# A change to a kernel

A Trainium2 kernel in raw Bass. Each change is traced through the code before it is run; then its result is given, and at the end why.

## The inputs

From the reference program:

~~~python
kernel_name = 'mk_conv_seq_d1_conv_nchw256_3f3193'
_drawn_inputs = setup_inputs
def setup_inputs(seed: int = 0):
    np.random.seed(seed)
    _w = jnp.asarray
    def _rec_inputs():
        import jax
        import jax.numpy as jnp
        _gk = jax.random.key(seed)
        x = -0.0002023 + 1 * jax.random.normal(jax.random.fold_in(_gk, 1), (32, 256, 28, 28), jnp.float32)
        return x
    x = _rec_inputs()
    def _L0_conv_setup():
        import jax, jax.numpy as jnp
        import numpy as np
        KH = KW = 9
        PAD = KH // 2
        NUM_LEVELS = 2
        ANG_LEVELS = 6
        FACBASE = 2
        NBINS = NUM_LEVELS * ANG_LEVELS
        BH, BW = (4, 3)
        EPS = 1e-05
        DN = ('NCHW', 'OIHW', 'NCHW')
        def _logpolar_masks():
            masks = np.zeros((NBINS, 1, KH, KW), np.float32)
            cy, cx = (KH // 2, KW // 2)
            two_pi = 2.0 * np.pi
            for i in range(KH):
                for j in range(KW):
                    dy, dx = (i - cy, j - cx)
                    r = np.hypot(dy, dx)
                    if r < 1.0:
                        continue
                    lev = int(np.floor(np.log(r) / np.log(FACBASE)))
                    lev = min(max(lev, 0), NUM_LEVELS - 1)
                    th = np.arctan2(dy, dx) % two_pi
                    ang = min(int(th / (two_pi / ANG_LEVELS)), ANG_LEVELS - 1)
                    masks[lev * ANG_LEVELS + ang, 0, i, j] = 1.0
            cnt = masks.sum(axis=(1, 2, 3), keepdims=True)
            return masks / np.maximum(cnt, 1.0)
        _MASKS = _logpolar_masks()
        def log_pooling(x):
            B, C, H, W = x.shape
            k = jnp.asarray(_MASKS, dtype=x.dtype)
            y = jax.lax.conv_general_dilated(x.reshape(B * C, 1, H, W), k, (1, 1), [(PAD, PAD), (PAD, PAD)], dimension_numbers=DN)
            y = y.reshape(B, C, BH, BW, H, W)
            y = y.transpose(0, 1, 4, 2, 5, 3)
            return y.reshape(B, C, BH * H, BW * W)
        key = jax.random.key(seed)
        ks = jax.random.split(key, 4)
        B, C, H, W = (32, 256, 28, 28)
        return {'x': jax.random.normal(ks[0], (B, C, H, W), jnp.float32), 'w_conv1': jax.random.normal(ks[1], (C, C, BH, BW), jnp.float32) * 0.02, 'w_center': jax.random.normal(ks[2], (C, C, 1, 1), jnp.float32) * 0.05, 'b_center': jax.random.normal(ks[3], (C,), jnp.float32) * 0.01, 'gamma': jnp.ones((C,), jnp.float32), 'beta': jnp.zeros((C,), jnp.float32)}
    _L0_conv_all = _L0_conv_setup()
    _L0_conv_in = {k: v for k, v in _L0_conv_all.items() if k in ('w_conv1', 'w_center', 'b_center', 'gamma', 'beta', )}
    del _L0_conv_all
    return {
        "x": x,
        "L0_conv_w_conv1": _L0_conv_in["w_conv1"],
        "L0_conv_w_center": _L0_conv_in["w_center"],
        "L0_conv_b_center": _L0_conv_in["b_center"],
        "L0_conv_gamma": _L0_conv_in["gamma"],
        "L0_conv_beta": _L0_conv_in["beta"],
    }
def setup_inputs(seed=0):
    import zlib
    import numpy as np
    out = dict(_drawn_inputs(seed))
    spreads = {'L0_conv_gamma': (1.0, 0.2), 'L0_conv_beta': (0.0, 0.1)}
    factors = {}
    for name, (base, spread) in spreads.items():
        noise = np.random.default_rng([zlib.crc32(name.encode()), seed]).standard_normal(out[name].shape)
        drawn = base * np.exp(spread * noise) if base else spread * noise
        out[name] = jnp.asarray(drawn.astype(out[name].dtype))
    for name, factor in factors.items():
        out[name] = (out[name] * factor).astype(out[name].dtype)
    return out
~~~

## The kernel

This version passes the check below. Parts that the changes do not touch are left out, as marked.

~~~python
from contextlib import ExitStack
import concourse.bass as bass
import numpy as np
from concourse import mybir
def conv_bn_relu_program(nc, x, x_wide, w_raw, w_side, b_center, gamma, beta, out, y_dram):
    F32 = mybir.dt.float32
    F32R = mybir.dt.float32r
    ALU = mybir.AluOpType
    ACT = mybir.ActivationFunctionType
    AXIS_X = mybir.AxisListType.X
    IMAGES, P, CH, W, H = x.shape
    EDGE, RIM = 2, 4
    TALL_PITCH = H + 2 * RIM
    CHANNELS = P * CH
    HW = H * W
    U = W // 2
    HALF = U * H
    EPS = 1e-5
    SHORTER = HALF - U
    TALL = H + 2
    RAW_A, RAW_C, RAW_D, RAW_F, RAW_MID, RAW_OUTER = 0, 1, 2, 3, 4, 7
    RAW = 13
    TAP_M1, TAP_M2, TAP_C, TAP_D, TAP_F, TAP_A, TAP_OUTER = 0, 3, 6, 7, 8, 9, 10
    TAPS = 16
    INNER_TAPS = TAP_OUTER
    GROUPS = [(TAP_M1, TAP_C, None, 0.25), (TAP_C, TAP_D, RAW_C, 1.0), (TAP_D, TAP_F, RAW_D, 0.5),
# ... lines 27 to 29 left out
    M_GROUP, INNER_GROUPS, FIRST_OUTER_GROUP = 1, 5, 6
    PAIRS = 3
    PAIR_PLACES = [[(1, 0), (0, 0)], [(1, 0), (0, 0)], [(0, 2), (0, 0)]]
    PAIR_SHAPE = [(U - 1, H), (U - 1, H), (U, H - 2)]
    HALF_PLANE = (U - 1) * H
    assert HALF_PLANE == U * (H - 2)
    PAIR = 4 * HALF_PLANE
    ROW3_H, ROW3V_H = H + 4, H + 5
    EDGES = 4
    ROW3_AT, ROW3V_AT = 3, 2
    ROW2_H = ENDS_H = TALL_PITCH
    X_PAD = (W + 2) * H
    BANK = 512
    MBANK = 2 * CH
    ctx = ExitStack()
    with ctx:
        def sb(name, size, dt=F32):
            return ctx.enter_context(nc.sbuf_tensor(name, [P, size], dt))
        def sem(name):
            return ctx.enter_context(nc.semaphore(name))
        def view(buf, first, *dims):
            whole = buf[:, :]
            return bass.AP(whole.tensor, whole.offset + first, [list(whole.ap[0]), *map(list, dims)])
        start_of, end_of, used = {}, {}, [0]
        with ExitStack() as phase1:
            def reused(name, size, dt=F32):
                size = -(-size // 8) * 8
                start_of[name] = used[0]
                used[0] += size
                end_of[name] = used[0]
                return phase1.enter_context(nc.sbuf_tensor(name, [P, size], dt))
            w_stage = reused("w_stage", CH * RAW * CHANNELS)
            spare = reused("spare", 10 * CH * HW - CH * RAW * CHANNELS)
            w_first = reused("w_first", 2 * INNER_TAPS * CHANNELS, F32R)
            w_first_outer = reused("w_first_outer", 2 * (TAPS - INNER_TAPS) * CHANNELS, F32R)
            d03 = reused("d03", ROW3_H * (W + 3) + EDGES)
            row2 = reused("row2", (W + 3) * ROW2_H)
            ends = reused("ends", W * ENDS_H)
            INNER = 6 * HALF
            inner_split = reused("inner_split", 2 * INNER, F32R)
            w_inner = reused("w_inner", 2 * INNER_TAPS * CHANNELS, F32R)
            pooled_split = reused("pooled_split", PAIRS * 2 * PAIR, F32R)
            w_outer = reused("w_outer", 2 * (TAPS - INNER_TAPS) * CHANNELS, F32R)
        PLACE = CH * HW
        PART = 16 * PLACE
# ... lines 75 to 77 left out
        def reused_view(first, *dims):
            if first < PART:
                return view(phase2, first, *dims)
            return view(phase2_rest, first - PART, *dims)
# ... lines 82 to 85 left out
        INNER_LOW = start_of["inner_split"] + INNER
        POOLED_LOW = start_of["pooled_split"] + PAIR
        def row3(first, *dims):
            return view(d03, ROW3_AT + first, *dims)
        def row3v(first, *dims):
            return reused_view(start_of["pooled_split"] + ROW3V_AT + first, *dims)
        def d_edges():
            return view(d03, 0, (TALL, 2 * U), (TALL - 1, 2))
        def row3v_edges():
            return row3v(-ROW3V_AT, (ROW3V_H, W + 3), (1, EDGES))
        def w_part(c, lo, tap):
            if tap < INNER_TAPS:
                return (w_first, w_inner)[c], (lo * INNER_TAPS + tap) * CHANNELS
            return (w_first_outer, w_outer)[c], (lo * (TAPS - INNER_TAPS) + tap - INNER_TAPS) * CHANNELS
        def w_sums(c, first, n):
            return view((y_stage, spare)[c], first * CHANNELS, (1, n * CHANNELS))
        SIDES = 3
        ALL_LO = len(GROUPS) + INNER_GROUPS
        def outer_weights(g):
            a, b = (t - INNER_TAPS for t in GROUPS[g][:2])
            n = (1, (b - a) * CHANNELS)
            return (view(w_outer, a * CHANNELS, n),
                    view(w_outer, (TAPS - INNER_TAPS + a) * CHANNELS, n),
                    view(spare, (6 + a) * CHANNELS, n))
        def first_middle(m, first, *dims):
            return view(spare, 12 * CHANNELS + m * CH * HW + first, *dims)
        LAST = IMAGES - 1
        PLACES = used[0] // PLACE
        SLOTS = 1 + PLACES // 2
        assert IMAGES % SLOTS == 0
        ROUNDS = IMAGES // SLOTS
        def places_within(name):
            return end_of[name] // PLACE
        AFTER_STAGE = places_within("spare")
        AFTER_FIRST_INNER = places_within("w_first")
        AFTER_FIRST = places_within("w_first_outer")
        AFTER_SUMS = places_within("ends")
        AFTER_INNER = places_within("w_inner")
        AFTER_PAIR = (start_of["pooled_split"] + 2 * 2 * PAIR) // PLACE
        ALL_PLACES = 2 * (SLOTS - 1)
        def tail_image(round_, d):
            turn = SLOTS * round_ + d
            return {0: LAST, 1: LAST - 1, LAST: 0}.get(turn, turn - 1)
        def y_place(image, first, *dims):
            if isinstance(image, int) and image == LAST - 1:
                return view(phase2, first, *dims)
            return view(y_stage, first, *dims)
        def y_slot(d):
            return y_stage[:, :] if d == 0 else reused_view(2 * (d - 1) * PLACE, (1, PLACE))
        def x_slot(d, o):
            if d == 0:
                return view(x_pad, o * X_PAD + 2 * H, (1, HW))
            return reused_view((2 * d - 1) * PLACE + o * HW, (1, HW))
        def x_slot_whole(d):
            if d == 0:
                return view(x_pad, 2 * H, (X_PAD, CH), (1, HW))
            return reused_view((2 * d - 1) * PLACE, (HW, CH), (1, HW))
# ... lines 143 to 154 left out
        bn_scale = sb("bn_scale", CH)
        bn_shift = sb("bn_shift", CH)
        acc = ctx.enter_context(nc.psum_tensor("acc", [P, 8 * BANK], F32))
        params_loaded = sem("params_loaded")
        w_loaded = [[sem(f"w_loaded{c}{part}") for part in range(2)] for c in range(CH)]
        w_sides_ready = sem("w_sides_ready")
        w_sums_ready = sem("w_sums_ready")
        w_moved = sem("w_moved")
        w_hi_ready = sem("w_hi_ready")
        w_lo_ready = sem("w_lo_ready")
        w_outer_hi_ready = sem("w_outer_hi_ready")
        w_outer_begun = sem("w_outer_begun")
        w_outer_lo_ready = [sem(f"w_outer_lo_ready{k}") for k in range(2)]
        zeroed = sem("zeroed")
        warmed_up = sem("warmed_up")
        x_loaded = [sem(f"x_loaded{c}") for c in range(CH)]
        d_ready = sem("d_ready")
        v_ready = sem("v_ready")
        inner_hi_ready = sem("inner_hi_ready")
        inner_lo_ready = sem("inner_lo_ready")
        row2_begun = sem("row2_begun")
        row2_ready = sem("row2_ready")
        ends_begun = sem("ends_begun")
        sum_turns = sem("sum_turns")
        row3_ready = sem("row3_ready")
# ... lines 180 to 207 left out
        WARM_UP = 70
        KINDS = 2
        MOMENTS = KINDS * CH
        FREE = 1
        def wait_from_one(engine, semaphore, count):
            if isinstance(count, int) and count <= 0:
                return
            engine.wait_ge(semaphore, count)
        block = ctx.enter_context(nc.Block())
        ZEROED = 9
        @block.gpsimd
        def _(pool):
# ... lines 220 to 227 left out
            def add_from(image, c, buf, first_column, n_columns):
                return pool.dma_start(view(buf, 0, (1, n_columns * TALL_PITCH)),
                                      x_wide[bass.ds(image, 1), :, c, bass.ds(
                                          (first_column + EDGE) * TALL_PITCH, n_columns * TALL_PITCH)]
                                      .rearrange("n p f -> p (n f)"), accum_op=ALU.add)
            def wait_first(semaphore, count):
                pool.wait_ge(semaphore, count)
                nc.gpsimd.sem_inc(sum_turns, 1)
            def image_sums(image):
                for c in range(CH):
                    s = CH * image + c
                    wait_first(row2_begun, s + 1)
                    add_from(image, c, row2, -1, W + 3).then_inc(row2_ready, 16)
                    wait_first(ends_begun, s + 1)
                    add_from(image, c, ends, 2, W).then_inc(ends_ready, 16)
                    if isinstance(image, int) and image == 0:
                        (sum_weights, low_outer_weights)[c]()
                    if isinstance(image, int) and image == 1 and c == 0:
                        add_first_middle()
            def sum_weights():
                pool.dma_start(w_sums(1, 3, 3), w_side[:, 0, :]).then_inc(w_sides_ready, 16)
                for k in range(1, SIDES):
                    wait_first(w_sides_ready, 16 * k)
                    pool.dma_start(w_sums(1, 3, 3), w_side[:, k, :], accum_op=ALU.add).then_inc(w_sides_ready, 16)
            def low_outer_weights():
                for g in range(INNER_GROUPS, len(GROUPS)):
                    high, low, whole = outer_weights(g)
                    wait_first(w_outer_begun, g - INNER_GROUPS + 1)
                    pool.dma_start(low.bitcast(F32), whole, accum_op=ALU.add).then_inc(w_outer_lo_ready[g - INNER_GROUPS], 16)
            def add_first_middle():
                wait_first(y_ready, CH + FREE)
                wait_first(first_spread, 1)
                for m in range(2):
                    if m > 0:
                        wait_first(first_added, 16 * m)
                    pool.dma_start(y_stage[:, :], first_middle(m, 0, (1, CH * HW)), accum_op=ALU.add)\
                        .then_inc(first_added, 16)
            image_sums(0)
            image_sums(1)
            with pool.Fori(2, IMAGES) as image:
                image_sums(image)
            for round_ in range(1, ROUNDS):
                for d in range(SLOTS):
                    pool.wait_ge(stored[d], 16 * round_)
                    pool.dma_start(x_slot_whole(d), x[tail_image(round_, d)].rearrange("p c w h -> p c (w h)"))\
                        .then_inc(tail_x_loaded[d], 16)
        @block.sync
        def _(sp):
            def load_x(image, c):
                sp.dma_start(view(x_pad, c * X_PAD + 2 * H, (1, HW)),
                             x[bass.ds(image, 1), :, c].rearrange("n p w h -> p (n w h)"))\
                    .then_inc(x_loaded[c], 16)
            def load_weights(c, part):
                first, end = ((0, RAW_OUTER), (RAW_OUTER, RAW))[part]
                sp.dma_start(view(w_stage, (c * RAW + first) * CHANNELS, (1, (end - first) * CHANNELS)),
                             w_raw[:, c, first:end, :].rearrange("p k o -> p (k o)"))\
                    .then_inc(w_loaded[c][part], 16)
            def image_steps(image, first=False, last=False):
                for c in range(CH):
                    if not last:
                        sp.wait_ge(row3_ready, CH * image + c + 1)
                        sp.wait_ge(v_ready, CH * image + c + 1)
                        sp.wait_ge(ends_begun, CH * image + c + 1)
                        load_x(image + 1, c)
                    if c == 0 and not first and not last:
                        sp.wait_ge(y_ready, CH * image + FREE)
                        sp.dma_start(y_dram[bass.ds(image - 1, 1)].rearrange("n p f -> p (n f)"),
                                     y_stage[:, :]).then_inc(y_saved, 16)
            def load_tail_y(round_, d):
                sp.dma_start(y_slot(d), y_dram[tail_image(round_, d)]).then_inc(tail_loaded[d], 16)
            def load_tail_x(round_, d):
                sp.dma_start(x_slot_whole(d), x[tail_image(round_, d)].rearrange("p c w h -> p c (w h)"))\
                    .then_inc(tail_loaded[d], 16)
            def load_places(first, end):
                for k in range(max(first, 1), min(end, ALL_PLACES)):
                    (load_tail_x if k % 2 else load_tail_y)(0, 1 + k // 2)
            load_x(0, 0)
            load_weights(0, 0)
            sp.wait_ge(row2_ready, 16)
            load_weights(0, 1)
            load_x(0, 1)
            load_weights(1, 0)
            load_weights(1, 1)
            for dst, src in ((bias, b_center), (gam, gamma), (bet, beta)):
                sp.dma_start(dst[:, :], src).then_inc(params_loaded, 16)
            image_steps(0, first=True)
            sp.wait_ge(first_added, 32)
            with sp.Fori(1, LAST - 2) as image:
                image_steps(image)
            image_steps(LAST - 2)
            sp.wait_ge(w_lo_ready, ALL_LO)
            for k in range(2):
                sp.wait_ge(w_outer_lo_ready[k], 16)
            sp.wait_ge(y_saved, 16 * (LAST - 3))
            load_places(1, 2)
            image_steps(LAST - 1)
            load_places(2, 9)
            image_steps(LAST, last=True)
            sp.wait_ge(y_saved, 16 * (LAST - 1))
            load_places(9, AFTER_STAGE)
            sp.wait_ge(inner_done, CH * IMAGES - 1)
            load_places(AFTER_STAGE, AFTER_FIRST_INNER)
            sp.wait_ge(pooled_done, PAIRS * (CH * IMAGES - 1))
            load_places(AFTER_FIRST_INNER, AFTER_FIRST)
# ... lines 332 to 347 left out
        def _(act):
            def split_weights(c, groups):
                for g in groups:
                    a, b, raw, factor = GROUPS[g]
                    if raw is None:
                        act.wait_ge(w_sums_ready, c + 1)
                        source = w_sums(c, 0, b - a)
                    else:
                        act.wait_ge(w_loaded[c][raw >= RAW_OUTER], 16)
                        source = view(w_stage, (c * RAW + raw) * CHANNELS, (1, (b - a) * CHANNELS))
                    dst, at = w_part(c, 0, a)
                    nc.scalar.activation(view(dst, at, (1, (b - a) * CHANNELS)), source, ACT.Copy,
                                         scale=factor).then_inc(w_hi_ready, 1)
            def begin_outer_weights(g):
                a, b, raw, factor = GROUPS[g]
                high, low, whole = outer_weights(g)
                source = view(w_stage, (RAW + raw) * CHANNELS, (1, (b - a) * CHANNELS))
                act.wait_ge(w_loaded[1][1], 16)
                nc.scalar.activation(high, source, ACT.Copy, scale=factor).then_inc(w_outer_hi_ready, 1)
                nc.scalar.activation(whole, source, ACT.Copy, scale=factor)
                act.wait_ge(w_outer_hi_ready, g - INNER_GROUPS + 1)
                nc.scalar.activation(low, high.bitcast(F32), ACT.Copy, scale=-1.0).then_inc(w_outer_begun, 1)
            def split_inner(s):
                act.wait_ge(v_ready, s + 1)
                nc.scalar.activation(view(inner_split, 0, (1, SD)), reused_view(INNER_LOW, (1, SD)), ACT.Copy)\
                    .then_inc(inner_hi_ready, 1)
                nc.scalar.activation(view(inner_split, SD, (HALF, 2), (H, U), (1, H)),
                                     view(d03, 2, (U * TALL - 2, 2), (TALL, U), (1, H)), ACT.Copy)\
                    .then_inc(inner_hi_ready, 1)
            def begin_sum(image, c, buf, n_columns, begun):
                act.wait_ge(x_loaded[c], 16 * (image + 1))
                nc.scalar.activation(view(buf, RIM, (TALL_PITCH, n_columns), (1, H)),
                                     view(x_pad, c * X_PAD, (H, n_columns), (1, H)), ACT.Copy).then_inc(begun, 1)
            def begin_row2(image, c):
                begin_sum(image, c, row2, W + 3, row2_begun)
            def begin_ends(image, c):
                begin_sum(image, c, ends, W, ends_begun)
            def split_pooled(s, j):
                act.wait_ge(pooled_ready, PAIRS * s + j + 1)
                nc.scalar.activation(view(pooled_split, 2 * j * PAIR, (1, PAIR)),
                                     reused_view(POOLED_LOW + 2 * j * PAIR, (1, PAIR)), ACT.Copy)\
                    .then_inc(pooled_hi_ready, 1)
            def copy_middle(image):
                act.wait_ge(m_done, image + 1)
                wait_from_one(act, y_measured, MOMENTS * image)
                if isinstance(image, int) and image == LAST:
                    act.wait_ge(y_saved, 16 * (LAST - 1))
                else:
                    wait_from_one(act, y_saved, 16 * image)
                for m in range(2):
                    nc.scalar.activation(y_place(image, m * H, (HW, CH), (2 * H, U), (1, H)),
                                         view(acc, (MBANK + CH * m) * BANK, (BANK, CH), (1, U), (U, H)), ACT.Copy)\
                        .then_inc(m_copied, 1)
            def copy_first_middle():
                act.wait_ge(m_done, 1)
                for m in range(2):
                    nc.scalar.activation(first_middle(m, 0, (HW, CH), (2 * H, U), (1, H)),
                                         view(acc, (MBANK + CH * m) * BANK, (BANK, CH), (1, U), (U, H)), ACT.Copy)\
                        .then_inc(m_copied, 1)
            def take_first():
                for m in range(2):
                    act.wait_ge(m_copied, m + 1 + FREE)
                    spread = nc.scalar.activation(first_middle(m, H, (HW, CH), (2 * H, U), (1, H)),
                                                  first_middle(m, 0, (HW, CH), (2 * H, U), (1, H)), ACT.Copy,
                                                  scale=(1.0, -1.0)[m])
                spread.then_inc(first_spread, 1)
                act.wait_ge(w_lo_ready, ALL_LO)
                act.wait_ge(pooled_done, PAIRS * CH)
                for o in range(CH):
                    nc.scalar.activation(view(y_stage, o * HW, (H, 2), (2 * H, U), (1, H)),
                                         view(acc, 2 * o * BANK, (BANK, 2), (H, U), (1, H)), ACT.Copy)\
                        .then_inc(y_ready, 1)
            def make_pivot():
                act.wait_ge(first_added, 32)
                for o in range(CH):
                    wait_from_one(act, pivot_ready, o)
                    nc.scalar.activation(unread[:, :], view(y_stage, o * HW, (1, HW)), ACT.Identity,
                                         scale=-1.0 / HW, accum_out=minus_pivot[:, o:o + 1])\
                        .then_inc(pivot_ready, 1)
            def measure(image, o):
                act.wait_ge(y_ready, CH * image + o + 1 + FREE)
                act.wait_ge(pivot_ready, CH)
                for kind, function in enumerate((ACT.Identity, ACT.Square)):
                    wait_from_one(act, y_measured, MOMENTS * image + KINDS * o + kind)
                    nc.scalar.activation(unread[:, :], y_place(image, o * HW, (1, HW)), function,
                                         bias=minus_pivot[:, o:o + 1],
                                         accum_out=sums[:, bass.ds((kind * CH + o) * IMAGES + image, 1)])\
                        .then_inc(y_measured, 1)
            def image_steps(image, first=False, second=False, last=False):
                for c in range(CH):
                    s = CH * image + c
                    if c == 0 and second:
                        copy_first_middle()
                    elif c == 0 and not first:
                        copy_middle(image - 1)
                    if first and c == 1:
                        begin_outer_weights(INNER_GROUPS)
                    split_inner(s)
                    if c == 0 and second:
                        take_first()
                    if c == 1 and second:
                        make_pivot()
                        measure(image - 1, 0)
                    if c == 1 and not first:
                        measure(image - 1, 1)
                    if first:
                        split_weights(c, range(len(GROUPS) if c == 0 else INNER_GROUPS))
                        act.wait_ge(warmed_up, 1)
                    if first and c == 1:
                        begin_outer_weights(INNER_GROUPS + 1)
                    following = (image, 1) if c == 0 else (image + 1, 0)
                    ended = last and c == CH - 1
                    split_pooled(s, 0)
                    act.wait_ge(pooled_ready, PAIRS * s + 2)
                    if not ended:
                        begin_row2(*following)
                    split_pooled(s, 1)
                    split_pooled(s, 2)
                    if not ended:
                        begin_ends(*following)
                    if c == 0 and not first and not second:
                        measure(image - 1, 0)
            act.sem_inc(m_copied, FREE)
# ... lines 471 to 486 left out
            for round_ in range(ROUNDS):
                for d in range(SLOTS):
                    turn = round_ * SLOTS + d
                    for o in range(CH):
                        act.wait_ge(scaled, CH * turn + o + 1)
                        nc.scalar.activation(x_slot(d, o), x_slot(d, o), ACT.Relu,
                                             bias=bn_shift[:, o:o + 1]).then_inc(relu_done, 1)
                    act.wait_ge(relu_done, CH * (turn + 1))
                    act.dma_start(out[tail_image(round_, d)].rearrange("p c w h -> p c (w h)"),
                                  x_slot_whole(d)).then_inc(stored[d], 16)
        @block.vector
        def _(dve):
            add = lambda out_, a, b: nc.vector.tensor_tensor(out_, a, b, ALU.add)
            sub = lambda out_, a, b: nc.vector.tensor_tensor(out_, a, b, ALU.subtract)
            chain = [0]
            def link(ins):
                chain[0] += 1
                ins.then_inc(bn_chain, 1)
                dve.wait_ge(bn_chain, chain[0])
            def transform_weights(c):
                def raw(k, n=1):
                    return view(w_stage, (c * RAW + k) * CHANNELS, (1, n * CHANNELS))
                def side(k):
                    return w_sums(0, 3 + k, 1)
                dve.wait_ge(w_loaded[c][0], 16)
                if c == 0:
                    nc.vector.scalar_tensor_tensor(out=side(0), in0=raw(RAW_F), scalar=2.0, in1=raw(RAW_D),
                                                   op0=ALU.mult, op1=ALU.add)
                    add(side(1), raw(RAW_A), raw(RAW_D))
                    nc.vector.scalar_tensor_tensor(out=side(2), in0=raw(RAW_C), scalar=2.0, in1=raw(RAW_A),
                                                   op0=ALU.mult, op1=ALU.add).then_inc(w_moved, 1)
                    dve.wait_ge(w_moved, 1)
                else:
                    dve.wait_ge(w_sides_ready, SIDES * 16)
                nc.vector.scalar_tensor_tensor(out=w_sums(c, 0, 3), in0=raw(RAW_MID, 3), scalar=2.0,
                                               in1=w_sums(c, 3, 3), op0=ALU.mult, op1=ALU.add)\
                    .then_inc(w_moved, 1)
                dve.wait_ge(w_moved, c + 2)
                nc.vector.scalar_tensor_tensor(out=w_sums(c, 3, 3), in0=raw(RAW_MID, 3), scalar=-2.0,
                                               in1=w_sums(c, 3, 3), op0=ALU.mult, op1=ALU.add)\
                    .then_inc(w_sums_ready, 1)
            def lo_of_weights(c, groups):
                for g in groups:
                    a, b, raw, factor = GROUPS[g]
                    dve.wait_ge(w_hi_ready, c * len(GROUPS) + g + 1)
                    if raw is None:
                        source = w_sums(c, 0, b - a)
                    else:
                        source = view(w_stage, (c * RAW + raw) * CHANNELS, (1, (b - a) * CHANNELS))
                    hi, hi_at = w_part(c, 0, a)
                    lo, lo_at = w_part(c, 1, a)
                    nc.vector.scalar_tensor_tensor(
                        out=view(lo, lo_at, (1, (b - a) * CHANNELS)), in0=source, scalar=factor,
                        in1=view(hi, hi_at, (1, (b - a) * CHANNELS)).bitcast(F32),
                        op0=ALU.mult, op1=ALU.subtract).then_inc(w_lo_ready, 1)
            every_other_column = (2 * H, U), (1, H)
            def take_middle(image):
                dve.wait_ge(m_copied, 2 * image + 2 + FREE)
                even, odd = (y_place(image, q * H, (HW, CH), *every_other_column) for q in range(2))
                add(even, even, odd).then_inc(middle_summed, 1)
                dve.wait_ge(middle_summed, image + 1)
                nc.vector.scalar_tensor_tensor(out=odd, in0=odd, scalar=-2.0, in1=even,
                                               op0=ALU.mult, op1=ALU.add).then_inc(middle_taken, 1)
            def take_y(image):
                dve.wait_ge(pooled_done, PAIRS * CH * (image + 1))
                dve.wait_ge(middle_taken, image + 1 + FREE)
                for o in range(CH):
                    y = y_place(image, o * HW, (H, 2), (2 * H, U), (1, H))
                    add(y, view(acc, 2 * o * BANK, (BANK, 2), (H, U), (1, H)), y).then_inc(y_ready, 1)
            def pooled_place(s, j, first, *dims):
                wait_from_one(dve, pooled_done, PAIRS * s - PAIRS + j + 1)
                return reused_view(POOLED_LOW + 2 * j * PAIR + first, *dims)
            def pooled_sums(s, j, box, box_at, box_between, box_h, other, other_at, other_between, other_h):
                u, h = PAIR_SHAPE[j]
                add(pooled_place(s, j, 0, (PAIR // 2, 2), (h, 2 * u), (1, h)),
                    box(box_at, (box_between, 2), (box_h, 2 * u), (1, h)),
                    view(other, other_at, (other_between, 2), (other_h, 2 * u), (1, h))).then_inc(pooled_ready, 1)
            def short_sum(s, m):
                u, h = PAIR_SHAPE[2]
                return add(pooled_place(s, 2, m * PAIR // 2, (HALF_PLANE, 2), (h, u), (1, h)),
                           row3(ROW3_H + 1 + 4 * m, (ROW3_H, 2), (2 * ROW3_H, u), (1, h)),
                           view(ends, RIM - 2 + 6 * m, (ENDS_H, 2), (2 * ENDS_H, u), (1, h)))
            def lo_of_pooled(s, j):
                dve.wait_ge(pooled_hi_ready, PAIRS * s + j + 1)
                sub(view(pooled_split, (2 * j + 1) * PAIR, (1, PAIR)),
                    reused_view(POOLED_LOW + 2 * j * PAIR, (1, PAIR)),
                    view(pooled_split, 2 * j * PAIR, (1, PAIR)).bitcast(F32))\
                    .then_inc(pooled_lo_ready, 1)
            def columns(c, first_column, step, n, *more):
                return view(x_pad, c * X_PAD + (first_column + 2) * H, *more, (step * H, n), (1, H))
# ... lines 577 to 592 left out
            def lo_of_sums(s):
                dve.wait_ge(inner_hi_ready, 2 * s + 1)
                sub(view(inner_split, INNER, (1, SD)), reused_view(INNER_LOW, (1, SD)),
                    view(inner_split, 0, (1, SD)).bitcast(F32)).then_inc(inner_lo_ready, 1)
            def lo_of_shifted(s):
                dve.wait_ge(inner_hi_ready, 2 * s + 2)
                sub(view(inner_split, INNER + SD, (HALF, 2), (H, U), (1, H)),
                    view(d03, 2, (U * TALL - 2, 2), (TALL, U), (1, H)),
                    view(inner_split, SD, (HALF, 2), (H, U), (1, H)).bitcast(F32)).then_inc(inner_lo_ready, 1)
            def three_columns(image, c):
# ... lines 603 to 605 left out
                wait_from_one(dve, pooled_done, PAIRS * s - PAIRS + 1)
                if not (isinstance(image, int) and s == 0):
                    nc.vector.memset(row3v_edges(), 0.0)
                dve.wait_ge(inner_lo_ready, 2 * s + 2)
                nc.vector.memset(row3(-ROW3_AT, (ROW3_H, W + 3), (1, EDGES)), 0.0)
                add(row3(1, (ROW3_H, W + 2), (1, H)), view(row2, 4, (ROW2_H, W + 2), (1, H)),
                    columns(c, 0, 1, W + 2)).then_inc(row3_ready, 1)
                dve.wait_ge(row3_ready, s + 1)
                add(row3v(2, (ROW3V_H, W + 2), (1, H + 1)), row3(0, (ROW3_H, W + 2), (1, H + 1)),
                    row3(1, (ROW3_H, W + 2), (1, H + 1))).then_inc(row3v_ready, 1)
            def boxes(s):
                dve.wait_ge(row3v_ready, s + 1)
                three = row3(1, (ROW3_H, W + 2), (1, H + 2))
                add(three, row3v(1, (ROW3V_H, W + 2), (1, H + 2)), three).then_inc(box3_ready, 1)
                dve.wait_ge(box3_ready, s + 1)
                four = row3v(0, (ROW3V_H, W + 2), (1, H + 3))
                add(four, four, row3v(2, (ROW3V_H, W + 2), (1, H + 3))).then_inc(box4_ready, 1)
            def first_sum(s):
                dve.wait_ge(box4_ready, s + 1)
                pooled_sums(s, 0, row3v, 0, 4 * ROW3V_H + 3, ROW3V_H, row2, 0, 5 * ROW2_H + 8, ROW2_H)
            def second_sum(s):
                dve.wait_ge(box3_ready, s + 1)
                pooled_sums(s, 1, row3, 4, 4 * ROW3_H - 4, ROW3_H, row2, 8, 5 * ROW2_H - 8, ROW2_H)
            def third_sum(s):
                dve.wait_ge(ends_ready, 16 * (s + 1))
                short_sum(s, 0)
                short_sum(s, 1).then_inc(pooled_ready, 1)
            def first_image():
                for c in range(CH):
                    differences(0, c)
                    transform_weights(c)
                    lo_of_sums(c)
                    lo_of_weights(c, range(INNER_GROUPS))
                    lo_of_shifted(c)
                    three_columns(0, c)
                    boxes(c)
                    first_sum(c)
                    second_sum(c)
                    if c == 0:
                        lo_of_weights(c, [FIRST_OUTER_GROUP - 1])
                    lo_of_pooled(c, 0)
                    third_sum(c)
                    if c == 0:
                        lo_of_weights(c, range(FIRST_OUTER_GROUP, len(GROUPS)))
                    lo_of_pooled(c, 1)
                    lo_of_pooled(c, 2)
            def image_steps(image, second=False):
                for c in range(CH):
                    s = CH * image + c
                    differences(image, c)
                    if c == 1:
                        lo_of_pooled(s - 1, PAIRS - 1)
                    elif not second:
                        take_middle(image - 1)
                    lo_of_sums(s)
                    lo_of_shifted(s)
                    three_columns(image, c)
                    boxes(s)
                    if not second and c == 0:
                        take_y(image - 1)
                    first_sum(s)
                    second_sum(s)
                    lo_of_pooled(s, 0)
                    third_sum(s)
                    lo_of_pooled(s, 1)
                    if c == CH - 1:
                        lo_of_pooled(s, PAIRS - 1)
# ... lines 673 to 687 left out
            link(sub(var[:, :], totals[:, CH:2 * CH], square[:, :]))
            nc.vector.tensor_scalar(var[:, :], var[:, :], 0.0, EPS, ALU.max, ALU.add).then_inc(var_ready, 1)
            dve.wait_ge(params_loaded, 48)
            dve.wait_ge(pivot_ready, CH)
            link(sub(mean[:, :], totals[:, 0:CH], minus_pivot[:, :]))
            link(add(mean[:, :], mean[:, :], bias[:, :]))
            link(sub(bn_shift[:, :], bias[:, :], mean[:, :]))
            dve.wait_ge(std_ready, 1)
            link(nc.vector.reciprocal(rstd[:, :], std[:, :]))
            link(nc.vector.tensor_tensor(newton[:, :], rstd[:, :], rstd[:, :], ALU.mult))
            link(nc.vector.tensor_tensor(newton[:, :], newton[:, :], var[:, :], ALU.mult))
            link(nc.vector.tensor_scalar(newton[:, :], newton[:, :], -0.5, 1.5, ALU.mult, ALU.add))
            link(nc.vector.tensor_tensor(rstd[:, :], rstd[:, :], newton[:, :], ALU.mult))
            link(nc.vector.tensor_tensor(bn_scale[:, :], rstd[:, :], gam[:, :], ALU.mult))
            link(nc.vector.tensor_tensor(bn_shift[:, :], bn_shift[:, :], bn_scale[:, :], ALU.mult))
            add(bn_shift[:, :], bn_shift[:, :], bet[:, :]).then_inc(bn_ready, 1)
            for round_ in range(ROUNDS):
                for d in range(SLOTS):
                    wait_from_one(dve, tail_loaded[d], 16 * round_ + 32 * (d > 0) - 16 * (d == 1))
                    wait_from_one(dve, tail_x_loaded[d], 16 * round_)
                    for o in range(CH):
                        nc.vector.scalar_tensor_tensor(
                            out=x_slot(d, o), in0=y_slot(d)[:, o * HW:(o + 1) * HW],
                            scalar=bn_scale[:, o:o + 1], in1=x_slot(d, o), op0=ALU.mult, op1=ALU.add)\
                            .then_inc(scaled, 1)
        @block.tensor
        def _(pe):
            def products(c, o, tap, place, buf, hi, lo, *dims, start=False, stop=False):
                hi_w, hi_at = w_part(c, 0, tap)
                lo_w, lo_at = w_part(c, 1, tap)
                hi_w, lo_w = (view(w, at + o * P, (1, P)) for w, at in ((hi_w, hi_at), (lo_w, lo_at)))
                hi_in, lo_in = view(buf, hi, *dims), view(buf, lo, *dims)
                nc.tensor.matmul(place, hi_w, hi_in, start=start, stop=False)
                nc.tensor.matmul(place, lo_w, hi_in, start=False, stop=False)
                return nc.tensor.matmul(place, hi_w, lo_in, start=False, stop=stop)
            pe.wait_ge(zeroed, 2)
            zeros = pooled_split[:, 2 * PAIR:2 * PAIR + HALF]
            for k in range(WARM_UP):
                warm = nc.tensor.matmul(view(acc, 7 * BANK, (1, HALF)), zeros[:, 0:P], zeros,
                                        start=True, stop=True)
            warm.then_inc(warmed_up, 1)
            with pe.Fori(0, IMAGES) as image:
                for c in range(CH):
                    s = CH * image + c
                    pe.wait_ge(w_lo_ready, c * len(GROUPS) + M_GROUP)
                    pe.wait_ge(inner_lo_ready, 2 * s + 1)
                    if c == 0:
                        pe.wait_ge(m_copied, 2 * image + FREE)
                    for m, (tap, data) in enumerate(((TAP_M1, D1), (TAP_M2, D2))):
                        for o in range(CH):
                            bank = (MBANK + CH * m + o) * BANK
                            products(c, o, tap + 1, view(acc, bank, (1, HALF)),
                                     inner_split, data, INNER + data, (1, HALF), start=c == 0)
                            products(c, o, tap, view(acc, bank + U, (1, SHORTER)),
                                     inner_split, data, INNER + data, (1, SHORTER))
                            last = products(c, o, tap + 2, view(acc, bank, (1, SHORTER)),
                                            inner_split, data + U, INNER + data + U, (1, SHORTER), stop=c == CH - 1)
                    if c == CH - 1:
                        last.then_inc(m_done, 1)
                    pe.wait_ge(w_lo_ready, c * len(GROUPS) + INNER_GROUPS)
                    pe.wait_ge(inner_lo_ready, 2 * s + 2)
                    for o in range(CH):
                        if c == 0:
                            pe.wait_ge(y_ready, CH * image + FREE)
                        for q, (with_v, with_d) in enumerate(((TAP_D, TAP_C), (TAP_A, TAP_F))):
                            place = view(acc, (2 * o + q) * BANK, (1, HALF))
                            at = VD + q * HALF
                            products(c, o, with_v, place, inner_split, at, INNER + at, (1, HALF), start=c == 0)
                            at = SD + q * HALF
                            last = products(c, o, with_d, place, inner_split, at, INNER + at, (1, HALF))
                    last.then_inc(inner_done, 1)
                    for j in range(PAIRS):
                        if c == 0:
                            pe.wait_ge(w_lo_ready, min(FIRST_OUTER_GROUP + j, len(GROUPS)))
                        elif j < 2:
                            pe.wait_ge(w_outer_lo_ready[j], 16)
                        pe.wait_ge(pooled_lo_ready, PAIRS * s + j + 1)
                        u, h = PAIR_SHAPE[j]
                        for m, (u0, h0) in enumerate(PAIR_PLACES[j]):
                            for o in range(CH):
                                for q in range(2):
                                    place = view(acc, (2 * o + q) * BANK + u0 * H + h0, (H, u), (1, h))
                                    between, step = (HALF_PLANE, h) if j == 2 else (h, 2 * h)
                                    at = 2 * j * PAIR + m * PAIR // 2 + q * between
                                    last = products(c, o, TAP_OUTER + 2 * j + m, place, pooled_split, at, at + PAIR,
                                                    (step, u), (1, h), stop=c == CH - 1 and j == PAIRS - 1 and m == 1)
                        last.then_inc(pooled_done, 1)
def kernel(x, L0_conv_w_conv1, L0_conv_w_center, L0_conv_b_center, L0_conv_gamma, L0_conv_beta):
# ... lines 776 to 785 left out
    by_half = np.arange(channels).reshape(128, halves).T.reshape(-1)
    w_raw = np.ascontiguousarray(w[:, order][:, :, by_half].reshape(128, halves, len(order), channels))
    a, c, d, f = (w_raw[:, 1, k] for k in range(4))
    w_side = np.stack([np.concatenate(part, axis=1) for part in ((d, d, a), (f, a, c), (f, np.zeros_like(a), c))], axis=1)
    def per_partition(v):
        return np.ascontiguousarray(np.asarray(v).reshape(128, -1))
# ... lines 792 to 805 left out
    args = [nc.dram_tensor(name, a.shape, f32, kind="ExternalInput").ap() for name, a in arrays.items()]
    out = nc.dram_tensor("out", (images, 128, halves, width, height), f32, kind="ExternalOutput").ap()
    y_dram = nc.dram_tensor("y_dram", (images, 128, halves * height * width), f32, kind="Internal").ap()
# ... lines 809 to 813 left out
~~~

## The check

Each version is built for the chip and then run in the instruction-level simulator with its race detector on. The run must end, and the outputs must be finite and agree with the reference within bounds. A version can fail by a data race, a semaphore race, a deadlock, NaN or inf, wrong values, a read of memory that it has not written, or a refusal by the build. The simulator fills memory that was never written with NaN and refuses most reads of bytes that still belong to an earlier tile.

## Change 1, to the kernel above

~~~diff
--- before.py
+++ after.py
@@ -100,13 +100,15 @@
         def w_sums(c, first, n):
             return view((y_stage, spare)[c], first * CHANNELS, (1, n * CHANNELS))
         SIDES = 3
-        ALL_LO = len(GROUPS) + INNER_GROUPS
-        def outer_weights(g):
+        OUTER_TURN = {(0, 6): 1, (1, 5): 2, (1, 6): 3}
+        ALL_LO = len(GROUPS) - 1 + INNER_GROUPS
+        def outer_weights(c, g):
             a, b = (t - INNER_TAPS for t in GROUPS[g][:2])
             n = (1, (b - a) * CHANNELS)
-            return (view(w_outer, a * CHANNELS, n),
-                    view(w_outer, (TAPS - INNER_TAPS + a) * CHANNELS, n),
-                    view(spare, (6 + a) * CHANNELS, n))
+            split = (w_first_outer, w_outer)[c]
+            return (view(split, a * CHANNELS, n),
+                    view(split, (TAPS - INNER_TAPS + a) * CHANNELS, n),
+                    view(spare, ((25, 6)[c] + a) * CHANNELS, n))
         def first_middle(m, first, *dims):
             return view(spare, 12 * CHANNELS + m * CH * HW + first, *dims)
         LAST = IMAGES - 1
@@ -164,7 +166,7 @@
         w_lo_ready = sem("w_lo_ready")
         w_outer_hi_ready = sem("w_outer_hi_ready")
         w_outer_begun = sem("w_outer_begun")
-        w_outer_lo_ready = [sem(f"w_outer_lo_ready{k}") for k in range(2)]
+        w_outer_lo_ready = [sem(f"w_outer_lo_ready{k}") for k in range(3)]
         zeroed = sem("zeroed")
         warmed_up = sem("warmed_up")
         x_loaded = [sem(f"x_loaded{c}") for c in range(CH)]
@@ -247,13 +249,18 @@
             def sum_weights():
                 pool.dma_start(w_sums(1, 3, 3), w_side[:, 0, :]).then_inc(w_sides_ready, 16)
                 for k in range(1, SIDES):
+                    if k == SIDES - 1:
+                        low_outer(0, INNER_GROUPS + 1)
                     wait_first(w_sides_ready, 16 * k)
                     pool.dma_start(w_sums(1, 3, 3), w_side[:, k, :], accum_op=ALU.add).then_inc(w_sides_ready, 16)
+            def low_outer(c, g):
+                high, low, whole = outer_weights(c, g)
+                wait_first(w_outer_begun, OUTER_TURN[c, g])
+                pool.dma_start(low.bitcast(F32), whole, accum_op=ALU.add)\
+                    .then_inc(w_outer_lo_ready[OUTER_TURN[c, g] - 1], 16)
             def low_outer_weights():
                 for g in range(INNER_GROUPS, len(GROUPS)):
-                    high, low, whole = outer_weights(g)
-                    wait_first(w_outer_begun, g - INNER_GROUPS + 1)
-                    pool.dma_start(low.bitcast(F32), whole, accum_op=ALU.add).then_inc(w_outer_lo_ready[g - INNER_GROUPS], 16)
+                    low_outer(1, g)
             def add_first_middle():
                 wait_first(y_ready, CH + FREE)
                 wait_first(first_spread, 1)
@@ -316,7 +323,7 @@
                 image_steps(image)
             image_steps(LAST - 2)
             sp.wait_ge(w_lo_ready, ALL_LO)
-            for k in range(2):
+            for k in range(3):
                 sp.wait_ge(w_outer_lo_ready[k], 16)
             sp.wait_ge(y_saved, 16 * (LAST - 3))
             load_places(1, 2)
@@ -358,14 +365,15 @@
                     dst, at = w_part(c, 0, a)
                     nc.scalar.activation(view(dst, at, (1, (b - a) * CHANNELS)), source, ACT.Copy,
                                          scale=factor).then_inc(w_hi_ready, 1)
-            def begin_outer_weights(g):
+            def begin_outer_weights(c, g):
                 a, b, raw, factor = GROUPS[g]
-                high, low, whole = outer_weights(g)
-                source = view(w_stage, (RAW + raw) * CHANNELS, (1, (b - a) * CHANNELS))
-                act.wait_ge(w_loaded[1][1], 16)
+                high, low, whole = outer_weights(c, g)
+                source = view(w_stage, (c * RAW + raw) * CHANNELS, (1, (b - a) * CHANNELS))
+                act.wait_ge(w_loaded[c][1], 16)
+                turn = OUTER_TURN[c, g]
                 nc.scalar.activation(high, source, ACT.Copy, scale=factor).then_inc(w_outer_hi_ready, 1)
                 nc.scalar.activation(whole, source, ACT.Copy, scale=factor)
-                act.wait_ge(w_outer_hi_ready, g - INNER_GROUPS + 1)
+                act.wait_ge(w_outer_hi_ready, turn)
                 nc.scalar.activation(low, high.bitcast(F32), ACT.Copy, scale=-1.0).then_inc(w_outer_begun, 1)
             def split_inner(s):
                 act.wait_ge(v_ready, s + 1)
@@ -441,7 +449,7 @@
                     elif c == 0 and not first:
                         copy_middle(image - 1)
                     if first and c == 1:
-                        begin_outer_weights(INNER_GROUPS)
+                        begin_outer_weights(1, INNER_GROUPS)
                     split_inner(s)
                     if c == 0 and second:
                         take_first()
@@ -451,10 +459,9 @@
                     if c == 1 and not first:
                         measure(image - 1, 1)
                     if first:
-                        split_weights(c, range(len(GROUPS) if c == 0 else INNER_GROUPS))
+                        split_weights(c, range(len(GROUPS) - 1 if c == 0 else INNER_GROUPS))
                         act.wait_ge(warmed_up, 1)
-                    if first and c == 1:
-                        begin_outer_weights(INNER_GROUPS + 1)
+                        begin_outer_weights(c, INNER_GROUPS + 1)
                     following = (image, 1) if c == 0 else (image + 1, 0)
                     ended = last and c == CH - 1
                     split_pooled(s, 0)
@@ -528,7 +535,7 @@
             def lo_of_weights(c, groups):
                 for g in groups:
                     a, b, raw, factor = GROUPS[g]
-                    dve.wait_ge(w_hi_ready, c * len(GROUPS) + g + 1)
+                    dve.wait_ge(w_hi_ready, c * (len(GROUPS) - 1) + g + 1)
                     if raw is None:
                         source = w_sums(c, 0, b - a)
                     else:
@@ -645,8 +652,6 @@
                         lo_of_weights(c, [FIRST_OUTER_GROUP - 1])
                     lo_of_pooled(c, 0)
                     third_sum(c)
-                    if c == 0:
-                        lo_of_weights(c, range(FIRST_OUTER_GROUP, len(GROUPS)))
                     lo_of_pooled(c, 1)
                     lo_of_pooled(c, 2)
             def image_steps(image, second=False):
@@ -729,7 +734,7 @@
             with pe.Fori(0, IMAGES) as image:
                 for c in range(CH):
                     s = CH * image + c
-                    pe.wait_ge(w_lo_ready, c * len(GROUPS) + M_GROUP)
+                    pe.wait_ge(w_lo_ready, c * (len(GROUPS) - 1) + M_GROUP)
                     pe.wait_ge(inner_lo_ready, 2 * s + 1)
                     if c == 0:
                         pe.wait_ge(m_copied, 2 * image + FREE)
@@ -744,7 +749,7 @@
                                             inner_split, data + U, INNER + data + U, (1, SHORTER), stop=c == CH - 1)
                     if c == CH - 1:
                         last.then_inc(m_done, 1)
-                    pe.wait_ge(w_lo_ready, c * len(GROUPS) + INNER_GROUPS)
+                    pe.wait_ge(w_lo_ready, c * (len(GROUPS) - 1) + INNER_GROUPS)
                     pe.wait_ge(inner_lo_ready, 2 * s + 2)
                     for o in range(CH):
                         if c == 0:
@@ -757,10 +762,10 @@
                             last = products(c, o, with_d, place, inner_split, at, INNER + at, (1, HALF))
                     last.then_inc(inner_done, 1)
                     for j in range(PAIRS):
-                        if c == 0:
-                            pe.wait_ge(w_lo_ready, min(FIRST_OUTER_GROUP + j, len(GROUPS)))
+                        if c == j == 0:
+                            pe.wait_ge(w_lo_ready, FIRST_OUTER_GROUP)
                         elif j < 2:
-                            pe.wait_ge(w_outer_lo_ready[j], 16)
+                            pe.wait_ge(w_outer_lo_ready[2 * c + j - 1], 16)
                         pe.wait_ge(pooled_lo_ready, PAIRS * s + j + 1)
                         u, h = PAIR_SHAPE[j]
                         for m, (u0, h0) in enumerate(PAIR_PLACES[j]):
~~~

### Trace

1. The hunks, in order.
- Helpers: new `OUTER_TURN`; `ALL_LO` becomes `len(GROUPS) - 1 + INNER_GROUPS`; `outer_weights(c, g)` picks `w_first_outer` or `w_outer`, with `whole` in `spare` at block 25+a or 6+a.
- Semaphores: `w_outer_lo_ready` grows from 2 to 3.
- Pool: `low_outer(0, 6)` goes between side sums 1 and 2; `low_outer_weights` covers c=1.
- SP: the wait covers 3 semaphores.
- ACT: `begin_outer_weights(c, g)`; `split_weights(0, ...)` loses its last group; `begin_outer_weights(c, INNER_GROUPS + 1)` runs for both c.
- DVE: the `w_hi_ready` stride shrinks; the last c=0 low part is removed.
- PE: `w_lo_ready` strides shrink; outer waits use `2 * c + j - 1`.

2. Number of groups. The old code indexed two semaphores by `g - INNER_GROUPS` over `range(INNER_GROUPS, len(GROUPS))`, and both were needed, so `len(GROUPS)` is 7. Group 5 starts at tap 10. The old PE wait of 6 for j=0 and 7 for j=1 and 2 makes group 5 taps 10-11 and group 6 taps 12-15. The keys (0,6), (1,5), (1,6) cover every call made.

3. Is the new begin call inside `if first`? `begin_outer_weights(c, INNER_GROUPS + 1)` has the indentation of `act.wait_ge(warmed_up, 1)`, so it runs for image 0 only: c=0 with g=6, c=1 with g=6. The separate `if first and c == 1` call is (1,5) and precedes it. ACT order is therefore turns 1, 2, 3, as the dictionary says. The wait `w_outer_hi_ready >= turn` meets 1, 2, 3 in turn.

4. Counts of `w_hi_ready`. c=0 splits `range(6)` and gives 6; c=1 splits `range(5)` and gives 11. DVE waits `c * 6 + g + 1`: 1 to 5, then 6 for group 5, then 7 to 11. Each wait has its own producer, none beyond 11.

5. Counts of `w_lo_ready`. DVE adds 5, then 1 for group 5, then 5: 11 in all, equal to the new `ALL_LO`. PE waits 1, 5, 6 for c=0 and 7, 11 for c=1. Could c=1's 7 be met by a c=0 increment? Only six c=0 increments exist now, so the seventh is c=1, g=0. SP and `take_first` wait for 11, which is reachable. In later images the counts remain satisfied.

6. PE outer waits. (c,j)=(0,0) waits `w_lo_ready` 6 for taps 10-11. (0,1) uses index 0, set by turn 1 = (0,6). (0,2) has no wait, but taps 14-15 belong to group 6, already awaited. (1,0) uses index 1 = (1,5); (1,1) index 2 = (1,6); (1,2) follows it. No negative index arises, since (0,0) takes the first branch.

7. Does `outer_weights(0, 6)` name the bytes PE reads? With a=2, high is at block 2 of `w_first_outer` and low at block 6+2=8, four blocks long. `w_part(0, lo, 12)` gives `(lo * 6 + 2)`, the same 2 and 8. Blocks 0-1 and 6-7 still come from `split_weights` and DVE's group 5. All taps are written before use.

8. Space inside `spare`. Its size is 10·2·784 − 2·13·256 = 15680 − 6656 = 9024 elements. The new `whole` is blocks 27-30, elements 6912 to 7936, within bounds. `w_sums(1, ...)` holds 0-1536; c=1's `whole` blocks hold 1536-3072; `first_middle` holds 3072-6208. Nothing overlaps 6912.

9. Source bytes. `(c * RAW + raw) * CHANNELS` with c=0 reads the outer part of `w_stage`, and `act.wait_ge(w_loaded[c][1], 16)` covers that DMA. For c=1 the offset equals the old `RAW + raw`.

10. Is `whole` finished when Pool's DMA reads it? It has no increment, but the next ACT instruction, the `low` activation, increments `w_outer_begun`. The Trainium skill's PSUM page says ScalarE's queue is strict FIFO and that engine-attached increments fire on completion. `low` completes behind `whole`, and `wait_first(w_outer_begun, 1)` holds the DMA. `low` itself reads `high` only after the hi semaphore, so that same-engine read is fenced.

11. Arithmetic. `low` becomes −high, then `accum_op=ALU.add` adds the scaled full weight, giving scaled minus high. That is the removed DVE expression `source * factor - hi`. An accumulating DMA must come from GpSimd according to the Trainium skill's DMA page; it does. Both sides are F32 with 1024 elements per partition, so no cast occurs. Low is stored without DVE's rounding to F32R; it is itself a small residual, and any rounding of it inside PE is second order. Values hold.

12. Does Pool block in a cycle? Pool: row2 s=0, ends s=0, side 0, wait 16, side 1, wait begun 1. ACT reaches begun 1 after `v_ready` 1, `w_sums_ready` 1 (c=0's transform, which uses no Pool side sum), both w_loaded[0] parts, and `warmed_up`. SP loads w_loaded[0][1] after `row2_ready` 16, issued earlier by Pool. The warm-up needs only `zeroed`. The call comes before any `split_pooled`. So begun 1 needs nothing behind Pool's block. The start of ACT's body is left out, but row2 and ends for s=0 must begin before `image_steps(0)`, since `split_pooled(0, 2)` inside c=0 depends on `ends_ready`.

13. Does delaying side 2 stall others? DVE's c=1 transform waits 48 in `w_sides_ready`; Pool gives it once begun is 1. PE c=0 j=1 waits for index 0, whose DMA goes out just there. Pool's row2 s=1 comes later, but ACT needs no such sum before begun 1. Waits of 16 and 32 on `w_sides_ready` still find one DMA of that semaphore in flight, as the interposed DMA uses its own.

14. What goes with the removed DVE block? Its `w_hi_ready` 7 wait ordered DVE after ACT's group 6 write and protected its `w_stage` read. DVE no longer touches those bytes. The next DVE op, `lo_of_pooled(c, 1)`, has its own `pooled_hi_ready` wait. PE's lost wait of 7 is replaced by the DMA semaphore, while pooled data keeps `pooled_lo_ready`.

15. Reuse of bytes at the tail. `spare` 6912-7936 lies at 13568-14592 of the arena, places 8 and 9. SP's loads of places 8 and 9 follow the loop over `range(3)`, which includes the new semaphore; the full 16 means the accumulate has read `whole`. `w_first_outer` is reused only after the `pooled_done` wait.

16. `wait_first` adds one more `sum_turns` increment. No printed line waits on it. `differences` is left out whole, `kernel` and `three_columns` partly.

17. Forecast: every new count closes and no new cycle appears. The riskiest access is Pool's accumulate into `w_first_outer` from `spare` block 27, fenced by `wait_first(w_outer_begun, OUTER_TURN[c, g])` before and `pe.wait_ge(w_outer_lo_ready[2 * c + j - 1], 16)` after. The version is expected to pass.

Verdict before the run: it passes the check (chance of passing: 91 in 100).

### Result

The version passed the check. It also gave the right result on a Trainium2 chip.

## Why change 1 passed

A near version failed with a data race:

~~~text
RaceCondition: Single-core race (core 0)
READ(w_outer) without proper synchronization with prior op WRITE(w_outer) that updates w_outer_lo_ready1 to 16, but this READ only waited on w_outer_lo_ready1 >= 0. The prior op is SDMA packets on SWDGE queue 0 (qPoolDynamic) engines 0,1,2,3,4,5,6,7,8,9,10,11,12,13,14,15 (#8 on engine 0).
Prior Instruction I-85 :  PL DMACopy out=[dt.float32@w_outer_set+1536:[[3072, 128], [1, 512]]] in=[dt.float32@spare_set+1536:[[9024, 128], [1, 512]]] queue=qPoolDynamic mode=Copy oob_is_err=True cce_op=AluOpType.add single_packet=False ant_dge_precooked=False  update:S[w_outer_lo_ready1]+=16
[cut]
~~~

From that version to this one:

~~~diff
--- before.py
+++ after.py
@@ -766,5 +766,5 @@
                             pe.wait_ge(w_lo_ready, FIRST_OUTER_GROUP)
                         elif j < 2:
-                            pe.wait_ge(w_outer_lo_ready[c + j - 1], 16)
+                            pe.wait_ge(w_outer_lo_ready[2 * c + j - 1], 16)
                         pe.wait_ge(pooled_lo_ready, PAIRS * s + j + 1)
                         u, h = PAIR_SHAPE[j]
~~~

The easiest place to break is the third index in PE's outer-tap waits. Three low parts now arrive by Pool accumulate DMA. `OUTER_TURN` gives (0,6), (1,5), (1,6) the semaphores 0, 1, 2. `w_outer_lo_ready[2 * c + j - 1]` gives PE index 0 at (c,j)=(0,1), 1 at (1,0) and 2 at (1,1). `c == j == 0` stays on `w_lo_ready`, because DVE still writes group 5 of c=0.

The near version had `c + j - 1`, so (1,0) waited on index 0 and (1,1) on index 1. The read of taps 10-11 in `w_outer` then had no wait on `w_outer_lo_ready1`. The message says this: the write is I-85, `w_outer_set+1536`, 512 elements, which is blocks 6-7, the low part of group 5. Its source, `spare_set+1536`, is block 6, the `whole` of (1,5). The READ "only waited on w_outer_lo_ready1 >= 0". The reading instruction is cut; it is likely the j=0, c=1 matmul with the low weights.

The rule comes from the message and the Trainium skill's DMA page: a wait for the full 16 of that DMA's own semaphore shows that its data has landed, and a lower count does not. `2 * c` supplies that wait.

The trace in hindsight. The forecast was right. Step 6 decided it: it ran the index for every (c,j) and paired each with its group, the mapping that the near version gets wrong. Steps 4, 5 and 8 recount correctly: 11 increments each on `w_hi_ready` and `w_lo_ready`, and `whole` at 6912-7936, clear of the 6208 where `first_middle` ends.



Step 10 takes "`low` completes behind `whole`" from a strict FIFO queue; the simulator's race detector accepted that order and the chip run gave right values. Step 11's words on F32R rounding were a guess; the check settles that the values stay within bounds. Step 12 leans on left-out lines for the start of row2 and ends, and for what `v_ready` needs; the finished run settles that no hang follows.

To carry over. When a change adds a producer DMA to an indexed family of completion semaphores, tabulate for every loop trip the index waited on against the index that the writer of those bytes increments.
